# A change to a kernel

A Trainium2 kernel in raw Bass. Each change is traced through the code before it is run; then its result is given, and at the end why.

## The inputs

From the reference program:

~~~python
kernel_name = 'mk_vit_tower_d1_tok_img1024_r4_d2c3ae'
~~~

The reference program's inputs, by name, type and shape:

~~~text
x: float32 [16, 3, 96, 96]
L0_tok_W1: float32 [768, 256]
L0_tok_b1: float32 [256]
L0_tok_W2: float32 [256, 256]
L0_tok_b2: float32 [256]
L0_attn_w_norm_in: float32 [256]
L0_attn_w_norm_out: float32 [256]
L0_attn_router_w1: float32 [256, 128]
L0_attn_router_w2: float32 [128, 3]
L0_attn_router_b2: float32 [3]
L0_attn_ttt_w1: float32 [256, 64]
L0_attn_ttt_b1: float32 [64]
L0_attn_ttt_w2: float32 [64, 32]
L0_attn_ttt_b2: float32 [32]
L0_attn_lambdas: float32 [8]
L0_attn_slr_wq1: float32 [256, 32]
L0_attn_slr_wq2: float32 [256, 32]
L0_attn_slr_wk1: float32 [256, 32]
L0_attn_slr_wk2: float32 [256, 32]
L0_attn_slr_wv: float32 [256, 32]
L0_attn_slr_wo: float32 [32, 256]
L0_attn_slr_lam: float32 []
L0_attn_landmarks: float32 [64, 256]
L0_attn_mix_w: float32 [512, 256]
L0_attn_bus_compress: float32 [256, 128]
L0_attn_bus_expand: float32 [128, 256]
L0_attn_bus_publish: float32 [128, 128]
L0_ffn_W_fc: float32 [1024, 256]
L0_ffn_W_proj: float32 [256, 1024]
~~~

## The kernel

This version passes the check below. Parts that the changes do not touch are left out, as marked.

~~~python
from contextlib import ExitStack
import numpy as np
import concourse.bass as bass
from concourse import mybir
ALU = mybir.AluOpType
ACT = mybir.ActivationFunctionType
F32 = mybir.dt.float32
F32R = mybir.dt.float32r
AX = mybir.AxisListType
P = 128
D = 256
DF = D // P
B = 16
GRID = 6
S = GRID * GRID
T = B * S
PATCH = 16
KP = 3 * PATCH * PATCH // P
# ... lines 19 to 21 left out
F = 1024
MF = F // P
PAIR = 2 * S
NPAIR = B // 2
HALF = 64
# ... lines 27 to 32 left out
G_IMAGES = (10, 6)
G_TILES = (3, 2)
G_FIRST = (0, G_IMAGES[0])
G_TOKENS = tuple(n * S for n in G_IMAGES)
G_AT = (0, G_TOKENS[0])
NG = len(G_IMAGES)
NB = max(G_IMAGES)
NT = sum(G_TILES)
GT = max(G_TOKENS)
TILES = [(g, G_AT[g] + j * (G_TOKENS[g] // G_TILES[g]), G_TOKENS[g] // G_TILES[g])
         for g in range(NG) for j in range(G_TILES[g])]
TILES_OF = [[t for t, tile in enumerate(TILES) if tile[0] == g] for g in range(NG)]
PAIRS_OF = [range(G_FIRST[g] // 2, (G_FIRST[g] + G_IMAGES[g]) // 2) for g in range(NG)]
# ... lines 46 to 49 left out
WC = 512
# ... lines 51 to 84 left out
def build(nc, v_d, pw0_d, pw1_d, a_d, b_d, c_d, f_d, p_d, out_d):
    thresholds = spike_thresholds()
    ctx = ExitStack()
    with ctx:
        def sb(name, shape, dtype=F32):
            return ctx.enter_context(nc.sbuf_tensor(name, shape, dtype))
        def sem(name):
            return ctx.enter_context(nc.semaphore(name))
        W0 = D + G_TOKENS[0]
        FIRST_HALF = D + G_TOKENS[0] // 2
# ... lines 95 to 100 left out
        def patches_of(x, k, g):
            at = k * W0 + D if g == 0 else KP * W0 + k * G_TOKENS[1]
            return x[:, at:at + G_TOKENS[g]]
        hid_hi = pw_hi[:, 0:MF * T].rearrange("p (m n) -> p m n", m=MF)
        hid_lo = pw_lo[:, 0:MF * T].rearrange("p (m n) -> p m n", m=MF)
# ... lines 106 to 110 left out
        wp = pw[:, DF * F:DF * F + MF * D]
        wf_hi, wf_lo = sb("wf_hi", [P, DF * F], F32R), sb("wf_lo", [P, DF * F], F32R)
        wp_hi, wp_lo = sb("wp_hi", [P, MF * D], F32R), sb("wp_lo", [P, MF * D], F32R)
# ... lines 114 to 128 left out
        image_sum = sb("image_sum", [P, NT, B])
# ... lines 130 to 142 left out
        h0 = sb("h0", [P, NT, D])
        stats = sb("stats", [P, NT, 6])
        mv = sb("mv", [P, NT, 2])
        ve = sb("ve", [P, NT, 2])
        rs = sb("rs", [P, NT, 2])
        nm = sb("nm", [P, NT, 2])
        xhat = sb("xhat", [P, NT, D])
        xT = sb("xT", [P, DF, T])
        a = sb("a", [P, NT, D])
        out2 = sb("out2", [P, NT, D])
# ... lines 153 to 157 left out
        Q_AT = [G_AT[g] + g * (HALF - S) for g in range(NG)]
        qs = sb("qs", [2 * DH, T + NG * (HALF - S)])
# ... lines 160 to 176 left out
        arc_m = sb("arc_m", [NB, NG])
        arc_b = sb("arc_b", [NB, NG])
        arc_s = sb("arc_s", [NB, NG])
        arc_r = sb("arc_r", [NB, NG])
        arc_p = sb("arc_p", [NB, NG, SLOTS])
# ... lines 182 to 184 left out
        ssq = sb("ssq", [P, NT])
        rve = sb("rve", [P, NT])
        rr = sb("rr", [P, NT])
        rms = sb("rms", [P, NT, D])
        h1p = sb("h1p", [P, NT, D])
        mean = sb("mean", [P, DF, P], F32R)
        row = sb("row", [P, DX], F32R)
        h1 = h1p
        osum, om, nm1, msum = (sb(n, [P, NT]) for n in ("osum", "om", "nm1", "msum"))
        var2 = sb("var2", [P, NT])
        theta = sb("theta", [P, NUM_STEPS])
        thr = sb("thr", [P, G_TILES[0], NUM_STEPS])
        ve2 = sb("ve2", [P, NT])
        rs2 = sb("rs2", [P, NT])
        cent, yhat = rms, out2
        f_hi, f_lo = sb("f_hi", [P, DF, T], F32R), sb("f_lo", [P, DF, T], F32R)
        relu = sb("relu", [P, NBUF, GT])
        square = sb("square", [P, NBUF, GT])
        count, result = xhat, a
        image_row_f = relu[0:QUAD, 0, :]
        bank = [ctx.enter_context(nc.psum_tensor(f"bank{i}", [P, 512], F32)) for i in range(8)]
# ... lines 206 to 212 stand in the diff
            if t in TILES_OF[0]:
                return bank[XT_BANKS[t] + f][:, 0:P]
            return bank[XT_BANKS[t]][:, f * P:(f + 1) * P]
        ps_qk = [bank[0][:, 0:n] for n in G_TOKENS]
        ps_v = [bank[1 - g][:, g * D:g * D + len(js) * DH].rearrange("p (j d) -> p j d", d=DH)
                for g, js in enumerate(PAIRS_OF)]
        def image_rows(b, n):
            return slice(HALF * (b % 2), HALF * (b % 2) + n)
        BOTH = HALF + S
        ps_lw = bank[1][0:SLOTS + DH, D:2 * D]
        ps_pe = bank[3][:, 512 - DX:512]
        def ps_bus(f):
# ... lines 225 to 231 stand in the diff
            return bank[5][:, 0:B][:, images_of(g)]
        def ps_lg(g):
            return bank[5][:, B:4 * B].rearrange("p (j b) -> p j b", j=3)[:, :, images_of(g)]
        def ps_rexp(g):
            return bank[5][:, REXP_AT:REXP_AT + B][:, images_of(g)]
        def ps_arc(g):
            return bank[4][0:G_IMAGES[g], 0:SLOTS]
        def ps_arct(g):
            return bank[4][0:SLOTS, SLOTS:SLOTS + G_IMAGES[g]]
        def ps_pt(g, i):
            n = len(PAIRS_OF[g])
            if g == 0:
                return bank[i][0:S, 0:n * HALF].rearrange("p (j q) -> p j q", j=n)
            return bank[0][0:S, 0:n * P].rearrange("p (j i q) -> p i j q", i=2, q=HALF)[:, i, :, :]
        def ps_c(g):
            n = len(PAIRS_OF[g])
# ... lines 248 to 254 stand in the diff
        M_AT, ROW_AT, REXP_AT = 64, P, 400
        def ps_o(t):
            b_, at = O_AT[t]
            return bank[b_][:, at:at + D]
        def ps_x(t):
            return bank[X_BANKS[t]][:, 0:DX]
        def ps_m(g, f):
            return bank[BUS_BANKS[g]][:, M_AT + f * NB:M_AT + f * NB + G_IMAGES[g]]
        def ps_xm(f):
            return bank[BUS_BANKS[1]][:, f * G_TOKENS[1]:f * G_TOKENS[1] + D]
        def ps_row(g):
            return bank[BUS_BANKS[g]][:, ROW_AT:ROW_AT + DX]
        def ps_yt(t):
            b_, at = YT_AT[t]
            return bank[b_][:, at:at + D].rearrange("p (f n) -> p f n", f=DF)
        def ps_f(i):
            return bank[FC_BANKS[i % len(FC_BANKS)]][:, 0:G_TOKENS[i // MF]]
        def ps_y(i):
            t, _, cols, b_ = Y_PARTS[i]
            return bank[b_][0:TILES[t][2], 0:cols]
        names = """v_in warm_ready out2_ready row_ready row_taken a_in b_in c_in f_in p_in const_zero
        const_ready pad_ready lam_ready mixs_ready ones_ready weighed_ready msumt_ready w1lo_ready pwhi_ready pwlo_ready half_high
        wfhi_ready wflo_ready wphi_ready wplo_ready z_ready hidden_ready h_ready h0_ready
        stats_ready mv_ready ve_ready rs_ready nm_ready xhat_ready a_ready xt_ready xt_act xt_dve
        lw_ready pe_ready bus_ready lw_taken pe_taken bus_taken qk_ready q_taken k_taken v_ready
        v_taken route_ready r_ready rexp_ready rden_ready rrec_ready rhid_ready lg_ready lg_added
        lg_max lg_shift lg_exp lg_sum lg_gsum lg_rec gate_ready pfull_ready s_ready smax_ready
        sh_ready se_ready ssum_ready srec_ready sfac_ready neg_ready sp_ready probs_ready pt_ready
        pt_taken c_ready c_taken arc_ready arcm_ready arcb_ready arce_ready arcr_ready arcp_ready
# ... lines 284 to 287 left out
        expand_ready theta_ready buslo_ready meanhi_ready rowlo_ready nm1_ready cent_ready msum_ready var2_ready
# ... lines 289 to 329 left out
        def _(pool):
# ... lines 331 to 341 left out
            for g in range(NG):
                at = Q_AT[g] + G_TOKENS[g]
                g_.memset(qs[:, at:at + HALF - S], 0.0).then_inc(s["pad_ready"], 1)
# ... lines 345 to 347 left out
            for g in range(NG):
                t_, n_ = TILES_OF[g][0], TILES[TILES_OF[g][0]][2]
                part = image_sum[:, t_:t_ + G_TILES[g], :]
                g_.affine_select(out=part, in_=part, compare_op=ALU.is_ge, fill=0.0, base=G_AT[g],
                                 pattern=[[n_, G_TILES[g]], [-S, B]],
                                 channel_multiplier=1).then_inc(s["const_zero"], 1)
            pool.wait_ge(s["const_zero"], 4)
            for g in range(NG):
                t_, n_ = TILES_OF[g][0], TILES[TILES_OF[g][0]][2]
                part = image_sum[:, t_:t_ + G_TILES[g], :]
                g_.affine_select(out=part, in_=part, compare_op=ALU.is_ge, fill=0.0, base=S - 1 - G_AT[g],
                                 pattern=[[-n_, G_TILES[g]], [S, B]],
# ... lines 360 to 378 left out
            def ln_power(t):
                n = TILES[t][2]
                pool.wait_ge(s["ve_ready"], t + 1)
                g_.tensor_tensor(rs[0:n, t, :], ve[0:n, t, :], minus_half[0:n, :], ALU.pow).then_inc(s["rs_ready"], 1)
# ... lines 383 to 396 left out
            def ln2_power(t):
                n = TILES[t][2]
                pool.wait_ge(s["ve2_ready"], t - G_TILES[0] + 1)
# ... lines 400 to 408 left out
            def low_part(w, hi, lo, c, n, hi_ready, lo_ready):
                pool.wait_ge(hi_ready, n + 1)
                at = slice(c * WC, (c + 1) * WC)
                g_.tensor_tensor(lo[:, at], w[:, at], hi[:, at].bitcast(F32), ALU.subtract).then_inc(lo_ready, 1)
            def wf_low(n):
                low_part(wf, wf_hi, wf_lo, WF_ORDER[n], n, s["wfhi_ready"], s["wflo_ready"])
            def wp_low(c):
                low_part(wp, wp_hi, wp_lo, c, c, s["wphi_ready"], s["wplo_ready"])
            def hid_low(i):
                g, m = divmod(i, MF)
                pool.wait_ge(s["square_ready"], i + 1)
                pool.wait_ge(s["hidhi_ready"], i + 1)
                g_.tensor_tensor(hid_lo[:, m, group_span(g)], square[:, i % NBUF, 0:G_TOKENS[g]],
                                 hid_hi[:, m, group_span(g)].bitcast(F32),
                                 ALU.subtract).then_inc(s["hidlo_pool"], 1)
            ln_power(0)
            pool.wait_ge(s["esum_ready"], 1)
# ... lines 426 to 433 stand in the diff
            wf_low(2)
            g_.memset(image_row_f, 1.0).then_inc(s["row_zero"], 1)
            pool.wait_ge(s["row_zero"], 1)
            g_.affine_select(out=image_row_f, in_=image_row_f, compare_op=ALU.is_ge, fill=0.0,
                             base=0, pattern=[[1, GT]], channel_multiplier=-S).then_inc(s["row_zero"], 1)
            pool.wait_ge(s["row_zero"], 2)
# ... lines 440 to 445 stand in the diff
            for t in TILES_OF[0]:
                add_residual(t)
            wp_low(0)
            wp_low(1)
            pool.wait_ge(s["probs_ready"], NG)
            wp_low(2)
            hid_low(0)
            hid_low(1)
            wp_low(3)
            hid_low(3)
            hid_low(4)
            rms_power(3)
            rms_power(4)
            hid_low(6)
# ... lines 460 to 462 left out
            for t in TILES_OF[0]:
                scaled_thresholds(t)
            for t in TILES_OF[1]:
                ln2_power(t)
            for i in range(MF, NG * MF):
                if i not in LOW_BY_DVE:
                    hid_low(i)
        @block.scalar
        def _(act):
# ... lines 472 to 476 left out
            for k in range(KP):
                at = slice(k * W0, (k + 1) * W0) if k > 0 else slice(D, FIRST_HALF)
                act.wait_ge(pw0_in[k], 16)
                e.activation(pw_hi[:, at], pw[:, at], ACT.Copy).then_inc(s["pwhi_ready"], 1)
            def patches_high(h):
                n1 = K1 * G_TOKENS[1]
                at = slice(G1 + h * n1, G1 + (h + 1) * n1)
                act.wait_ge(pw1_in[h], 16)
                e.activation(pw_hi[:, at], pw[:, at], ACT.Copy).then_inc(s["pwhi_ready"], 1)
# ... lines 486 to 490 left out
            def normed(t):
                n = TILES[t][2]
                act.wait_ge(s["nm_ready"], t + 1)
                e.activation(xhat[0:n, t, :], h0[0:n, t, :], ACT.Identity, bias=nm[0:n, t, 1:2],
                             scale=rs[0:n, t, 1:2]).then_inc(s["xhat_ready"], 1)
            def layernorm(t):
                n = TILES[t][2]
                e.activation(a[0:n, t, :], h0[0:n, t, :], ACT.Identity, bias=nm[0:n, t, 0:1],
                             scale=rs[0:n, t, 0:1]).then_inc(s["a_ready"], 1)
            def take_xt(t):
                _, t0, n = TILES[t]
                act.wait_ge(s["xt_ready"], t + 1)
                for f in range(1 if t in TILES_OF[0] else DF):
                    last = e.activation(xT[:, f, t0:t0 + n], ps_xt(t, f)[:, 0:n], ACT.Copy,
                                        scale=w_in[:, f:f + 1])
                last.then_inc(s["xt_act"], 1)
# ... lines 507 to 510 left out
            def take_v(g):
                act.wait_ge(s["v_ready"], 2 * (g + 1))
                j0, n = PAIRS_OF[g][0], len(PAIRS_OF[g])
                e.activation(vs[0:BOTH, j0:j0 + n, :], ps_v[g][0:BOTH, :, :],
                             ACT.Copy).then_inc(s["v_taken"], 1)
            def router_hidden(g):
                act.wait_ge(s["r_ready"], 2 * (g + 1))
                e.activation(ps_rexp(g), ps_hid(g), ACT.Exp, scale=-1.0 / S).then_inc(s["rexp_ready"], 1)
            def exps(g):
                j0, n = PAIRS_OF[g][0], len(PAIRS_OF[g])
                act.wait_ge(s["sh_ready"], g + 1)
                e.activation(se[:, :, j0:j0 + n, :], sh[:, :, j0:j0 + n, :], ACT.Exp).then_inc(s["se_ready"], 1)
            def exp_router(g):
                act.wait_ge(s["lg_shift"], g + 1)
                e.activation(ps_lg(g), ps_lg(g), ACT.Exp).then_inc(s["lg_exp"], 1)
# ... lines 526 to 530 left out
            def take_probs(g):
                j0, n = PAIRS_OF[g][0], len(PAIRS_OF[g])
                act.wait_ge(s["pt_ready"], 2 * (g + 1))
                for i in range(2):
                    e.activation(probs_t[i * HALF:i * HALF + S, j0:j0 + n, :], ps_pt(g, i)[:, :, 0:S],
                                 ACT.Copy).then_inc(s["pt_taken"], 1)
# ... lines 537 to 543 left out
            def take_row(g):
                act.wait_ge(s["row_ready"], g + 1)
                e.activation(row[0:HALF, :], ps_row(g)[0:HALF, :], ACT.Copy).then_inc(s["row_taken"], 1)
            def make_h1(t):
                n = TILES[t][2]
                act.wait_ge(s["msum_ready"], t + 1)
                e.activation(h1[0:n, t, :], cent[0:n, t, :], ACT.Identity,
                             bias=msum[0:n, t:t + 1]).then_inc(s["h1_ready"], 1)
            def variance(t):
                n = TILES[t][2]
                act.wait_ge(s["cent_ready"], t + 1)
                act.wait_ge(s["ssq_ready"], NT)
# ... lines 556 to 571 left out
            def wp_high(c):
                high_part(wp, wp_hi, c, s["wphi_ready"])
            def high_part(w, hi, c, ready):
                at = slice(c * WC, (c + 1) * WC)
                e.activation(hi[:, at], w[:, at], ACT.Copy).then_inc(ready, 1)
            def relu_of(i):
                g = i // MF
# ... lines 579 to 582 left out
            def hid_high(i):
                g, m = divmod(i, MF)
# ... lines 585 to 597 left out
            for t in TILES_OF[0]:
                normed(t)
            for t in TILES_OF[0]:
                take_xt(t)
# ... lines 602 to 609 left out
            take_k(0)
            e.activation(loaded[:, 0:1], loaded[:, 1:2], ACT.Exp)
            router_hidden(0)
            act.wait_ge(s["f_in"], 16)
            wf_high(0)
            exps(0)
            act.wait_ge(s["pe_ready"], 1)
            e.activation(pub_exp[:, :], ps_pe, ACT.Copy).then_inc(s["pe_taken"], 1)
            take_v(0)
            normed(3)
            wf_high(1)
            take_xt(3)
            bus_high(0)
            bus_high(1)
            take_probs(0)
# ... lines 625 to 632 stand in the diff
            wp_high(1)
            layernorm(0)
            layernorm(1)
# ... lines 636 to 664 stand in the diff
                variance(t)
            take_row(1)
            for t in TILES_OF[0]:
                make_h1(t)
            variance(3)
            variance(4)
            make_h1(3)
            make_h1(4)
            f_high(3)
            f_high(4)
            for i in range(MF, NG * MF):
                relu_of(i)
                hid_high(i)
            t, c0, cols, _ = Y_PARTS[-1]
            _, t0, n = TILES[t]
# ... lines 680 to 683 left out
        def _(pe):
# ... lines 685 to 689 left out
            def keep_warm(b_, n):
                many = warm[:, :].unsqueeze(1).to_broadcast([P, 512 // P, P])
                for _ in range(n):
                    mm(bank[b_][:, :].rearrange("p (r n) -> p r n", n=P), warm[:, :], many, start=True, stop=True)
            def tokenizer_up(g, ks):
                def high_high(k):
# ... lines 696 to 699 left out
                    elif k == 0:
                        pe.wait_ge(s["pwhi_ready"], KP + 1)
                    elif k == K1:
# ... lines 703 to 705 left out
                def high_low(k):
                    if g == 0:
                        pe.wait_ge(s["pwlo_ready"], k + 1)
                    elif k % K1 == 0:
# ... lines 710 to 726 left out
            def tokenizer_down(t):
                g, t0, n = TILES[t]
                if t == 2:
                    pe.wait_ge(s["hidden_ready"], DF)
                for k in range(DF):
                    pe.wait_ge(s["hidden_ready"], DF * g + k + 1)
                    last = mm(ps_h(t)[0:n, :], hidden[:, k, t0:t0 + n], w2[:, k, :],
                              start=(k == 0), stop=(k == DF - 1))
                last.then_inc(s["h_ready"], 1)
# ... lines 736 to 739 left out
            def transpose_x(t):
                n = TILES[t][2]
                pe.wait_ge(s["xhat_ready"], t + 1)
                if t == 4:
                    pe.wait_ge(s["xt_act"], 4)
                transposes(lambda f: ps_xt(t, f), xhat[:, t, :], n).then_inc(s["xt_ready"], 1)
            def queries_keys(g):
                pe.wait_ge(s["xt_act"], TILES_OF[g][-1] + 1)
                pe.wait_ge(s["xt_dve"], G_TILES[0])
                if g >= 1:
                    pe.wait_ge(s["pt_taken"], 1)
# ... lines 751 to 754 left out
            def values(g):
                for jj, j in enumerate(PAIRS_OF[g]):
                    for k in range(DF):
                        for b in (2 * j, 2 * j + 1):
                            last = mm(ps_v[g][image_rows(b, S), jj, :], xT[:, k, b * S:(b + 1) * S],
                                      wv[:, k, :], start=(k == 0), stop=(k == DF - 1))
                            if j == PAIRS_OF[g][-1] and k == DF - 1:
                                last.then_inc(s["v_ready"], 1)
# ... lines 763 to 776 left out
            def router_up(g):
                pe.wait_ge(s["route_ready"], g + 1)
                for k in range(DF):
                    for h in (slice(0, HALF), slice(HALF, P)):
                        last = mm(ps_hid(g)[h, :], rw1[:, k, h], route[:, k, images_of(g)],
                                  start=(k == 0), stop=(k == DF - 1))
                        if k == DF - 1:
                            last.then_inc(s["r_ready"], 1)
# ... lines 785 to 797 left out
            def arc_transpose(g):
                nb = G_IMAGES[g]
                pe.wait_ge(s["arcp_ready"], g + 1)
                nc.tensor.transpose(ps_arct(g), arc_p[0:nb, g, :], ident[0:nb, 0:nb]).then_inc(s["arct_ready"], 1)
            def transpose_probs(g):
                pe.wait_ge(s["probs_ready"], g + 1)
                pe.wait_ge(s["v_taken"], g + 1)
                for jj, j in enumerate(PAIRS_OF[g]):
                    if g == 0:
                        for i in range(2):
                            at = slice(i * HALF, (i + 1) * HALF)
                            last = nc.tensor.transpose(ps_pt(g, i)[:, jj, :], probs[at, j, :], ident[at, at])
                            if j == PAIRS_OF[g][-1]:
                                last.then_inc(s["pt_ready"], 1)
                    else:
                        last = nc.tensor.transpose(bank[0][0:S, jj * P:(jj + 1) * P], probs[:, j, :], ident[:, :])
                if g == 1:
                    last.then_inc(s["pt_ready"], 2)
            def context(g):
                pe.wait_ge(s["v_taken"], g + 1)
                if g >= 1:
                    pe.wait_ge(s["pfull_ready"], NG)
                pe.wait_ge(s["pt_taken"], 2 * (g + 1))
# ... lines 821 to 827 left out
            def mixer(g, part, tiles=None, ks=range(DF)):
                if part == 1:
                    pe.wait_ge(s["mixs_ready"], DF)
                    pe.wait_ge(s["ssm_ready"], DF * g + ks[-1] + 1)
                for t in tiles or TILES_OF[g]:
                    _, t0, n = TILES[t]
                    for k in ks:
                        left, right = (xT, mix[:, DF + k, :]) if part == 0 else (ssm, mix_ssm[:, k, :])
                        mm(ps_o(t)[0:n, :], left[:, k, t0:t0 + n], right,
                           start=(part == 0 and k == 0 and O_AT[t][1] == 0), stop=False,
                           skip_group_check=True)
            def mixer_end(g):
                pe.wait_ge(s["c_taken"], 2 * (g + 1))
                pe.wait_ge(s["arc_taken"], g + 1)
                for t in TILES_OF[g]:
                    _, t0, n = TILES[t]
                    last = mm(ps_o(t)[0:n, :], comb[:, t0:t0 + n], lmwo_mix[:, :],
                              start=False, stop=True, skip_group_check=True)
                    if t + 1 == NT or O_AT[t + 1][0] != O_AT[t][0]:
                        last.then_inc(s["o_ready"], 1)
            def image_means(g, tiles=None):
                for t in tiles or TILES_OF[g]:
                    pe.wait_ge(s["out2_ready"], t + 1)
                    for f in range(DF):
                        n = TILES[t][2]
                        for h in (slice(0, HALF), slice(HALF, P)):
                            last = mm(ps_m(g, f)[h, :], out2[0:n, t, f * P + h.start:f * P + h.stop],
                                      image_sum[0:n, t, G_FIRST[g]:G_FIRST[g] + G_IMAGES[g]],
                                      start=(t == TILES_OF[g][0] and f == 0), stop=(t == TILES_OF[g][-1]),
                                      skip_group_check=True)
                            if t == TILES_OF[g][-1] and f == DF - 1:
                                last.then_inc(s["m_ready"], 1)
            def image_columns(t):
                n, at = TILES[t][2], TILES[t][1] - G_AT[1]
                pe.wait_ge(s["out2_ready"], t + 1)
                last = transposes(lambda f: ps_xm(f)[:, at:at + P], out2[:, t, :], n)
                if t == TILES_OF[1][-1]:
                    last.then_inc(s["m_ready"], 1)
            def bus_rows(g):
                pe.wait_ge(s["mean_ready"], g + 1)
                pe.wait_ge(s["buslo_ready"], DF)
                for k in range(DF):
                    mm(ps_row(g), mean[:, k, :], bus_lo[:, k, :], start=(k == 0), stop=False)
                    last = mm(ps_row(g), mean[:, k, :], bus_hi[:, k, :], start=False, stop=(k == DF - 1))
                last.then_inc(s["row_ready"], 1)
            def bus_spread(g):
                pe.wait_ge(s["row_base"], 16 * (P // QUAD))
                pe.wait_ge(s["row_taken"], g + 1)
                pe.wait_ge(s["rowlo_ready"], g + 1)
                for t in TILES_OF[g]:
                    _, t0, n = TILES[t]
                    at = t0 - G_AT[g]
                    mm(ps_x(t)[0:n, :], image_row[:, at:at + n], row[:, :],
                       start=True, stop=True).then_inc(s["x_ready"], 1)
            def transpose_y(t):
                n = TILES[t][2]
                if t in TILES_OF[0]:
                    pe.wait_ge(s["cent_ready"], t + 1)
                else:
                    pe.wait_ge(s["yhat_ready"], t - G_TILES[0] + 1)
                source = cent if t in TILES_OF[0] else yhat
                transposes(lambda f: ps_yt(t)[:, f, :], source[:, t, :], n).then_inc(s["yt_ready"], 1)
            def mlp_up(i):
# ... lines 891 to 898 stand in the diff
                elif before >= 0:
                    pe.wait_ge(s["square_ready"], before + 1)
                if g == 0 and m % (MF // 2) == 0:
                    pe.wait_ge(s["wflo_ready"], 2 + 2 * (m // (MF // 2)))
                for k in range(DF):
                    at = slice(k * F + m * P, k * F + (m + 1) * P)
                    mm(ps_f(i), wf_lo[:, at], f_hi[:, k, group_span(g)], start=(k == 0), stop=False)
                    mm(ps_f(i), wf_hi[:, at], f_hi[:, k, group_span(g)], start=False, stop=False)
                if m == 0:
                    pe.wait_ge(s["flo_ready"], TILES_OF[g][-1] + 1)
                for k in range(DF):
                    at = slice(k * F + m * P, k * F + (m + 1) * P)
                    last = mm(ps_f(i), wf_hi[:, at], f_lo[:, k, group_span(g)], start=False, stop=(k == DF - 1))
                last.then_inc(s["fc_ready"], 1)
# ... lines 913 to 921 stand in the diff
                        j = MF * g + m
                        if j in LOW_BY_DVE:
                            pe.wait_ge(s["hidlo_dve"], by_dve(j + 1))
                        else:
                            pe.wait_ge(s["hidlo_pool"], by_pool(j + 1))
                    if m * D % WC == 0 and t == 0:
                        pe.wait_ge(s["wplo_ready"], m * D // WC + 1)
                    at = slice(m * D + c0, m * D + c0 + cols)
                    last = mm_split(ps_y(i), (hid_hi[:, m, t0:t0 + n], hid_lo[:, m, t0:t0 + n]),
                                    (wp_hi[:, at], wp_lo[:, at]), start=(m == 0), stop=(m == MF - 1))
                if ms[-1] == MF - 1:
                    last.then_inc(s["y_ready"], 1)
            pe.wait_ge(s["warm_ready"], 1)
            keep_warm(7, WARM)
# ... lines 936 to 938 left out
            for t in TILES_OF[0]:
                tokenizer_down(t)
            tokenizer_up(1, range(1, 4))
            pe.wait_ge(s["const_ready"], 8)
            transpose_x(0)
            tokenizer_up(1, [4])
            pe.wait_ge(s["h0_ready"], G_TILES[0])
            transpose_x(1)
            tokenizer_up(1, [5])
            transpose_x(2)
            pe.wait_ge(s["b_in"], 16)
            pe.wait_ge(s["c_in"], 16)
            pe.wait_ge(s["xt_dve"], 2)
            for k in range(DF):
                last = mm(ps_lw, lmwo[:, k, :], mix[:, k, :], start=(k == 0), stop=(k == DF - 1))
            last.then_inc(s["lw_ready"], 1)
            queries_keys(0)
            tokenizer_down(3)
# ... lines 957 to 963 stand in the diff
            values(0)
            pe.wait_ge(s["h0_ready"], 4)
            mixer(0, 0, [1])
            router_logits(0)
            pe.wait_ge(s["pe_taken"], 1)
            pe.wait_ge(s["sh_ready"], 1)
            for f in range(DF):
# ... lines 971 to 977 stand in the diff
            transpose_probs(0)
# ... lines 979 to 1036 stand in the diff
            mlp_down(4)
        @block.vector
        def _(dve):
            v = nc.vector
            dve.wait_ge(s["w1first_in"], 16)
            v.tensor_copy(pw_hi[:, 0:D], pw[:, 0:D]).then_inc(s["w1first_hi"], 1)
            dve.wait_ge(pw0_in[0], 16)
            v.tensor_copy(pw_hi[:, FIRST_HALF:W0], pw[:, FIRST_HALF:W0]).then_inc(s["w1first_hi"], 1)
            dve.wait_ge(s["w1first_hi"], 2)
            for k in range(KP):
                dve.wait_ge(s["pwhi_ready"], k + 1)
                at = slice(k * W0 + D, (k + 1) * W0)
                v.tensor_tensor(pw_lo[:, at], pw[:, at], pw_hi[:, at].bitcast(F32),
                                ALU.subtract).then_inc(s["pwlo_ready"], 1)
            n1 = K1 * G_TOKENS[1]
            for h in range(2):
                at = slice(G1 + h * n1, G1 + (h + 1) * n1)
                if h == 0:
                    dve.wait_ge(s["pwhi_ready"], KP + 1)
                else:
                    dve.wait_ge(pw1_in[1], 16)
                    v.tensor_copy(pw_hi[:, at], pw[:, at]).then_inc(s["half_high"], 1)
                    dve.wait_ge(s["half_high"], 1)
                v.tensor_tensor(pw_lo[:, at], pw[:, at], pw_hi[:, at].bitcast(F32),
                                ALU.subtract).then_inc(s["pwlo_ready"], 1)
            def h0_add(t):
                n = TILES[t][2]
                dve.wait_ge(s["h_ready"], t + 1)
                v.tensor_tensor(h0[0:n, t, :], ps_h(t)[0:n, :], b2[0:n, :], ALU.add).then_inc(s["h0_ready"], 1)
            def h0_stats(t):
                n = TILES[t][2]
                dve.wait_ge(s["h0_ready"], t + 1)
                v.bn_stats(stats[0:n, t, :], h0[0:n, t, :]).then_inc(s["stats_ready"], 1)
            def h0_moments(t):
                n = TILES[t][2]
                dve.wait_ge(s["stats_ready"], t + 1)
                v.bn_aggr(mv[0:n, t, :], stats[0:n, t, :]).then_inc(s["mv_ready"], 1)
            def h0_var(t):
                n = TILES[t][2]
                dve.wait_ge(s["mv_ready"], t + 1)
                v.scalar_tensor_tensor(ve[0:n, t, :], var_scale[0:n, :], mv[0:n, t, 1:2], var_shift[0:n, :],
                                       ALU.mult, ALU.add).then_inc(s["ve_ready"], 1)
            def neg_mean(t):
                n = TILES[t][2]
                dve.wait_ge(s["rs_ready"], t + 1)
                v.tensor_scalar(nm[0:n, t, :], rs[0:n, t, :], mv[0:n, t, 0:1], -1.0,
                                ALU.mult, ALU.mult).then_inc(s["nm_ready"], 1)
            def take_xt(t):
                _, t0, n = TILES[t]
                dve.wait_ge(s["xt_ready"], t + 1)
                v.tensor_scalar(xT[:, 1, t0:t0 + n], ps_xt(t, 1)[:, 0:n], w_in[:, 1:2], None,
                                ALU.mult).then_inc(s["xt_dve"], 1)
            def route_of(g):
                for f in range(DF):
                    last = v.tensor_reduce(route[:, f, images_of(g)],
                                           xT[:, f, group_span(g)].rearrange("p (b s) -> p b s", s=S),
                                           AX.X, ALU.add)
                last.then_inc(s["route_ready"], 1)
            def max_scores(g):
                j0, n = PAIRS_OF[g][0], len(PAIRS_OF[g])
                for i in range(2):
                    dve.wait_ge(s["s_ready"], 4 * (g + 1))
                    v.tensor_reduce(smax[:, i, j0:j0 + n], ps_s(g, i), AX.X, ALU.max).then_inc(s["smax_ready"], 1)
            def shift_scores(g):
                j0, n = PAIRS_OF[g][0], len(PAIRS_OF[g])
                for i in range(2):
                    dve.wait_ge(s["smax_ready"], 2 * g + i + 1)
                    last = v.tensor_tensor(sh[:, i, j0:j0 + n, :], ps_s(g, i),
                                           smax[:, i, j0:j0 + n].unsqueeze(2).to_broadcast([P, n, S]),
                                           ALU.subtract)
                last.then_inc(s["sh_ready"], 1)
            def scan(g, f):
                v.tensor_tensor_scan(ssm[:, f, group_span(g)], lam_scan[:, f, 0:G_TOKENS[g]],
                                     xT[:, f, group_span(g)], 0.0, ALU.mult, ALU.add).then_inc(s["ssm_ready"], 1)
            def probs_factors(g):
                j0, n = PAIRS_OF[g][0], len(PAIRS_OF[g])
                dve.wait_ge(s["se_ready"], g + 1)
                v.tensor_reduce(ssum[:, :, j0:j0 + n], se[:, :, j0:j0 + n, :], AX.X, ALU.add).then_inc(s["ssum_ready"], 1)
                dve.wait_ge(s["ssum_ready"], g + 1)
                v.reciprocal(srec[:, :, j0:j0 + n], ssum[:, :, j0:j0 + n]).then_inc(s["srec_ready"], 1)
                dve.wait_ge(s["srec_ready"], g + 1)
                v.tensor_scalar(srec[:, 1, j0:j0 + n], srec[:, 1, j0:j0 + n], neg_lam[:, :], None,
                                ALU.mult).then_inc(s["sfac_ready"], 1)
# ... lines 1120 to 1128 left out
            def router_hidden(g):
# ... lines 1130 to 1175 left out
            def arc_probs(g):
# ... lines 1177 to 1180 left out
                v.tensor_scalar(arc_p[0:nb, g, :], ps_arc(g), arc_r[0:nb, g:g + 1], None,
                                ALU.mult).then_inc(s["arcp_ready"], 1)
# ... lines 1183 to 1212 left out
            def take_mean(g):
                nb = G_IMAGES[g]
                sums = bank[BUS_BANKS[g]][:, M_AT:M_AT + DF * NB].rearrange("p (f b) -> p f b", f=DF)[:, :, 0:nb]
                dve.wait_ge(s["m_ready"], g + 2)
                if g == 1:
                    columns = bank[BUS_BANKS[1]][:, 0:DF * G_TOKENS[1]]
                    sums = bank[BUS_BANKS[1]][:, DF * G_TOKENS[1]:DF * (G_TOKENS[1] + nb)].rearrange("p (f b) -> p f b", f=DF)
# ... lines 1220 to 1234 left out
            def centered(t):
                n = TILES[t][2]
                dve.wait_ge(s["x_ready"], t + 1)
                dve.wait_ge(s["nm1_ready"], t + 1)
                dve.wait_ge(s["h1p_ready"], t + 1)
                v.scalar_tensor_tensor(cent[0:n, t, :], ps_x(t)[0:n, 0:D], nm1[0:n, t:t + 1], h1p[0:n, t, :],
                                       ALU.add, ALU.add).then_inc(s["cent_ready"], 1)
            def token_mean(t):
                n = TILES[t][2]
                dve.wait_ge(s["cent_ready"], t + 1)
                v.tensor_tensor(msum[0:n, t:t + 1], ps_x(t)[0:n, D:D + 1], nm1[0:n, t:t + 1],
                                ALU.subtract).then_inc(s["msum_ready"], 1)
# ... lines 1247 to 1250 left out
            def make_yhat(t):
                n = TILES[t][2]
                dve.wait_ge(s["rs2_ready"], t - G_TILES[0] + 1)
# ... lines 1254 to 1260 left out
            def square_of(i):
                g = i // MF
                dve.wait_ge(s["relu_ready"], i + 1)
                before = i - NBUF
                if before in LOW_BY_DVE:
                    dve.wait_ge(s["hidlo_dve"], by_dve(before + 1))
                elif before >= 0:
                    dve.wait_ge(s["hidlo_pool"], by_pool(before + 1))
                to = ps_f(i) if i in LOW_BY_DVE else square[:, i % NBUF, 0:G_TOKENS[g]]
                v.tensor_tensor(to, ps_f(i), relu[:, i % NBUF, 0:G_TOKENS[g]], ALU.mult).then_inc(s["square_ready"], 1)
            def hid_low(i):
                g, m = divmod(i, MF)
                dve.wait_ge(s["square_ready"], i + 1)
                dve.wait_ge(s["hidhi_ready"], i + 1)
                v.tensor_tensor(hid_lo[:, m, group_span(g)], ps_f(i), hid_hi[:, m, group_span(g)].bitcast(F32),
                                ALU.subtract).then_inc(s["hidlo_dve"], 1)
            def spike_step(i, j):
# ... lines 1278 to 1280 left out
                over = thr[0:n, t, j:j + 1] if t in TILES_OF[0] and j < NUM_STEPS else thresholds[min(j, NUM_STEPS - 1)]
                if j == 0:
                    dve.wait_ge(s["y_ready"], i + 1)
                    dve.wait_ge(s["thr_ready"], min(t + 1, G_TILES[0]))
                    v.tensor_scalar(count_, ps_y(i), over, None,
                                    ALU.is_gt).then_inc(s["count_ready"], 1)
                elif j < NUM_STEPS:
# ... lines 1288 to 1298 left out
            def last_spikes(i):
# ... lines 1300 to 1302 left out
                for j in range(NUM_STEPS + 1):
                    for h in range(2):
                        at = slice(c0 + h * half, c0 + (h + 1) * half)
# ... lines 1306 to 1308 left out
                        count_ = count[0:n, t, at]
# ... lines 1310 to 1313 left out
                        elif j < NUM_STEPS:
# ... lines 1315 to 1317 left out
                        else:
                            dve.wait_ge(s["count_ready"], done + 2 * (j - 1) + h + 1)
                            v.scalar_tensor_tensor(result[0:n, t, at], count_, 1.0 / NUM_STEPS,
                                                   h1[0:n, t, at], ALU.mult, ALU.add).then_inc(s["result_ready"], 1)
            dve.wait_ge(s["v_in"], 16)
            v.tensor_scalar(neg_lam[:, :], slr_lam, -1.0, None, ALU.mult).then_inc(s["neg_ready"], 1)
            dve.wait_ge(s["a_in"], 16)
            dve.wait_ge(s["const_ready"], 8)
            h0_add(0)
            h0_stats(0)
            h0_add(1)
            h0_moments(0)
            h0_var(0)
            h0_stats(1)
            h0_add(2)
            h0_moments(1)
            h0_var(1)
            neg_mean(0)
            h0_stats(2)
            h0_moments(2)
            h0_var(2)
            neg_mean(1)
            neg_mean(2)
            for t in TILES_OF[0]:
                take_xt(t)
            dve.wait_ge(s["xt_act"], G_TILES[0])
            dve.wait_ge(s["xt_dve"], G_TILES[0])
            route_of(0)
            dve.wait_ge(s["lam_ready"], 2 * DF + 1)
            scan(0, 0)
            scan(0, 1)
            h0_add(3)
            h0_stats(3)
            h0_moments(3)
            h0_var(3)
# ... lines 1353 to 1383 stand in the diff
            mixer_out(1)
            mixer_add(0)
# ... lines 1386 to 1425 stand in the diff
            take_mean(1)
            row_low(1)
            spikes(0, 0, 1)
            centered(3)
            centered(4)
            token_mean(3)
            token_mean(4)
            h1_var(3)
            spikes(0, 1, 3)
            h1_var(4)
            make_yhat(3)
            spikes(0, 3, 4)
            make_yhat(4)
            spikes(0, 4)
# ... lines 1440 to 1444 left out
            for i in range(MF, NG * MF):
                square_of(i)
                if i in LOW_BY_DVE:
                    hid_low(i)
                elif later:
# ... lines 1450 to 1493 left out
~~~

## The check

Each version is built for the chip and then run in the instruction-level simulator with its race detector on. The run must end, and the outputs must be finite and agree with the reference within bounds. A version can fail by a data race, a semaphore race, a deadlock, NaN or inf, wrong values, a read of memory that it has not written, or a refusal by the build. The simulator fills memory that was never written with NaN and refuses most reads of bytes that still belong to an earlier tile.

## Change 1, to the kernel above

~~~diff
--- before.py
+++ after.py
@@ -206,7 +206,7 @@
         def ps_z(g, m):
             return bank[2 * g + m][:, 0:G_TOKENS[g]]
         XT_BANKS = [6, 0, 4, 0, 0]
-        H_BANKS = [4, 5, 0, 2, 4]
+        H_BANKS = [4, 5, 0, 2, 0]
         def ps_h(t):
             return bank[H_BANKS[t]][:, 0:D]
         def ps_xt(t, f):
@@ -225,7 +225,8 @@
             return bank[6 + f][:, 0:DX]
         def ps_s(g, i):
             n = len(PAIRS_OF[g])
-            return bank[6 + i][:, 0:n * S].rearrange("p (j k) -> p j k", j=n)
+            b_, at = (6 + i, 0) if g == 0 else (5, 64 + i * n * S)
+            return bank[b_][:, at:at + n * S].rearrange("p (j k) -> p j k", j=n)
         def images_of(g):
             return slice(G_FIRST[g], G_FIRST[g] + G_IMAGES[g])
         def ps_hid(g):
@@ -248,7 +249,7 @@
             return bank[(4, 5)[g]][:, 0:n * S].rearrange("p (j q) -> p j q", j=n)
         O_AT = [(3, 0), (2, 0), (2, D), (1, 0), (1, D)]
         Y_PARTS = [(0, 0, D, 4), (1, 0, D, 5), (2, 0, D, 1), (3, 0, D, 0), (4, 0, D, 4)]
-        X_BANKS = [2, 6, 3, 1, 7]
+        X_BANKS = [2, 6, 3, 6, 7]
         YT_AT = [(7, 0), (4, 0), (0, 0), (0, 0), (2, 0)]
         FC_BANKS = [6, 2, 3, 7]
         BUS_BANKS = [3, 0]
@@ -426,8 +427,7 @@
             g_.tensor_scalar(emean[:, :], esum[:, :], -1.0 / D, None, ALU.mult).then_inc(s["emean_ready"], 1)
             for t in TILES_OF[0][1:]:
                 ln_power(t)
-            for t in TILES_OF[1]:
-                ln_power(t)
+            ln_power(3)
             pool.wait_ge(s["probs_ready"], 1)
             wf_low(0)
             wf_low(1)
@@ -440,6 +440,7 @@
             g_.affine_select(out=image_row_f, in_=image_row_f, compare_op=ALU.is_ge, fill=0.0,
                              base=S - 1, pattern=[[-1, GT]], channel_multiplier=S).then_inc(s["row_zero"], 1)
             g_.memset(mean[:, :, :].bitcast(F32), 0.0).then_inc(s["pad_ready"], 1)
+            ln_power(4)
             for t in TILES_OF[0]:
                 rms_power(t)
             wf_low(3)
@@ -625,8 +626,6 @@
             exp_router(0)
             exp_arc(0)
             wf_high(2)
-            normed(4)
-            take_xt(4)
             wf_high(3)
             act.wait_ge(s["p_in"], 16)
             wp_high(0)
@@ -636,29 +635,33 @@
             squares(0)
             squares(1)
             squares(2)
+            normed(4)
+            layernorm(2)
+            take_xt(4)
+            wp_high(2)
             take_q(1)
             take_k(1)
-            layernorm(2)
-            wp_high(2)
+            take_row(0)
+            take_v(1)
             exp_arc(1)
-            take_row(0)
-            exps(1)
-            router_hidden(1)
-            take_v(1)
             f_high(0)
             f_high(1)
             f_high(2)
             wp_high(3)
-            layernorm(3)
-            layernorm(4)
             for i in range(MF):
                 relu_of(i)
-                if i == 2:
+                if i == 0:
+                    exps(1)
+                    router_hidden(1)
+                if i == 3:
+                    exp_router(1)
+                if i == 4:
                     take_probs(1)
                 hid_high(i)
                 if i == 0:
-                    exp_router(1)
-                if i == 4:
+                    layernorm(3)
+                    layernorm(4)
+                if i == 5:
                     squares(3)
                     squares(4)
             for t in TILES_OF[0]:
@@ -891,8 +894,8 @@
                 g, m = divmod(i, MF)
                 if m == 0:
                     pe.wait_ge(s["fhi_ready"], TILES_OF[g][-1] + 1)
-                if m == 0 and g == 0:
-                    pe.wait_ge(s["msum_ready"], G_TILES[0])
+                if m == 0:
+                    pe.wait_ge(s["msum_ready"], TILES_OF[g][-1] + 1)
                 before = i - len(FC_BANKS)
                 if before in LOW_BY_DVE:
                     pe.wait_ge(s["hidlo_dve"], by_dve(before + 1))
@@ -913,9 +916,7 @@
             def mlp_down(i, ms=range(MF)):
                 t, c0, cols, _ = Y_PARTS[i]
                 g, t0, n = TILES[t]
-                if ms[0] == 0 and i == 2:
-                    pe.wait_ge(s["msum_ready"], 4)
-                elif ms[0] == 0 and i >= 4:
+                if ms[0] == 0 and i >= 4:
                     pe.wait_ge(s["result_ready"], i - 3)
                 for m in ms:
                     if t == TILES_OF[g][0]:
@@ -957,7 +958,6 @@
             router_up(0)
             pe.wait_ge(s["pad_ready"], 1 + NG)
             scores(0)
-            tokenizer_down(4)
             pe.wait_ge(s["expand_ready"], 2)
             mm(ps_pe, publish_t, expand_x[:, :], start=True, stop=True).then_inc(s["pe_ready"], 1)
             pe.wait_ge(s["lw_taken"], 1)
@@ -971,7 +971,6 @@
                 mm(ps_bus(f), compress_t[:, f * P:(f + 1) * P], pub_exp[:, :],
                    start=True, stop=True).then_inc(s["bus_ready"], 1)
             transpose_x(3)
-            pe.wait_ge(s["h0_ready"], NT)
             arc_logits(0)
             mixer(0, 0, [0])
             pe.wait_ge(s["xt_act"], 4)
@@ -979,58 +978,59 @@
             mixer(0, 1, [0, 1])
             context(0)
             arc_transpose(0)
+            mixer(0, 0, [2])
+            pe.wait_ge(s["pt_taken"], 1)
+            tokenizer_down(4)
+            mixer(0, 1, [2])
+            mixer_end(0)
+            mixer(1, 0, [3])
+            image_means(0, [0])
             pe.wait_ge(s["pt_taken"], 2)
             transpose_x(4)
-            mixer(0, 0, [2])
-            mixer(0, 1, [2])
-            mixer_end(0)
+            image_means(0, [1, 2])
+            bus_rows(0)
             queries_keys(1)
+            mixer(1, 0, [4])
+            pe.wait_ge(s["h0_ready"], NT)
             arc_logits(1)
-            router_up(1)
-            mixer(1, 0, [3])
+            bus_spread(0)
             scores(1)
-            image_means(0, [0])
-            mixer(1, 0, [4], [0])
-            image_means(0, [1, 2])
-            mixer(1, 0, [4], [1])
-            bus_rows(0)
+            values(1)
             mixer(1, 1, [3], [0])
-            values(1)
-            pe.wait_ge(s["sh_ready"], 2)
-            bus_spread(0)
-            mixer(1, 1, [3], [1])
             transpose_y(0)
             mixer(1, 1, [4], [0])
+            pe.wait_ge(s["arcp_ready"], NG)
             transpose_y(1)
             pe.wait_ge(s["v_taken"], NG)
             transpose_y(2)
-            mixer(1, 1, [4], [1])
+            mixer(1, 1, [3, 4], [1])
             for i in range(MF):
                 mlp_up(i)
                 if i == 0:
+                    arc_transpose(1)
+                    pe.wait_ge(s["sh_ready"], 2)
+                    router_up(1)
+                if i == 2:
                     router_logits(1)
-                if i == 1:
-                    arc_transpose(1)
-                if i == 2:
+                if i == 3:
                     transpose_probs(1)
-                if i == 3:
+                if i == 4:
                     context(1)
-                if i == 4:
+                if i == 5:
                     mixer_end(1)
-            mlp_down(0, range(5))
+            mlp_down(0)
             image_columns(3)
             image_columns(4)
-            mlp_down(0, range(5, MF))
-            mlp_down(1, range(1))
+            mlp_down(1, range(4))
             bus_rows(1)
-            mlp_down(1, range(1, 4))
+            mlp_down(1, range(4, 7))
             bus_spread(1)
-            mlp_down(1, range(4, MF))
-            mlp_down(2, range(3))
+            mlp_down(1, range(7, MF))
+            mlp_down(2, range(4))
             transpose_y(3)
-            mlp_down(2, range(3, 4))
+            mlp_down(2, range(4, 5))
             transpose_y(4)
-            mlp_down(2, range(4, MF))
+            mlp_down(2, range(5, MF))
             for i in range(MF, 2 * MF):
                 mlp_up(i)
             mlp_down(3)
@@ -1353,31 +1353,27 @@
             max_scores(0)
             neg_mean(3)
             shift_scores(0)
-            h0_add(4)
+            dve.wait_ge(s["neg_ready"], 1)
             router_hidden(0)
-            h0_stats(4)
-            dve.wait_ge(s["neg_ready"], 1)
             probs_factors(0)
-            h0_moments(4)
-            h0_var(4)
             make_probs(0)
             router_shift(0)
             arc_shift(0)
-            neg_mean(4)
             router_sums(0)
             router_gates(0)
             arc_probs(0)
             dve.wait_ge(s["pad_ready"], 1 + NG)
             gated_context(0)
             gated_arc(0)
-            dve.wait_ge(s["xt_act"], NT)
+            h0_add(4)
             bus_low(0)
+            h0_stats(4)
+            h0_moments(4)
+            h0_var(4)
             bus_low(1)
-            scan(1, 0)
-            route_of(1)
             dve.wait_ge(s["b_in"], 16)
             rms_arg(0)
-            scan(1, 1)
+            neg_mean(4)
             rms_arg(1)
             mixer_out(0)
             rms_arg(2)
@@ -1386,40 +1382,44 @@
             mixer_out(2)
             mixer_add(1)
             mixer_add(2)
+            take_mean(0)
+            dve.wait_ge(s["xt_act"], NT)
+            scan(1, 0)
+            scan(1, 1)
             arc_shift(1)
-            take_mean(0)
-            max_scores(1)
-            shift_scores(1)
             row_low(0)
             arc_probs(1)
             for t in TILES_OF[0]:
                 centered(t)
             for t in TILES_OF[0]:
                 token_mean(t)
+            max_scores(1)
             for t in TILES_OF[0]:
                 f_low(t)
+            shift_scores(1)
+            route_of(1)
+            square_of(0)
+            probs_factors(1)
             router_hidden(1)
-            probs_factors(1)
+            square_of(1)
             make_probs(1)
+            square_of(2)
             router_shift(1)
-            square_of(0)
-            square_of(1)
+            hid_low(2)
+            square_of(3)
             router_sums(1)
             router_gates(1)
-            square_of(2)
+            square_of(4)
             gated_context(1)
             gated_arc(1)
-            hid_low(2)
-            square_of(3)
-            square_of(4)
+            square_of(5)
+            hid_low(5)
             rms_arg(3)
             rms_arg(4)
-            square_of(5)
             mixer_out(3)
-            hid_low(5)
             mixer_out(4)
+            square_of(6)
             mixer_add(3)
-            square_of(6)
             mixer_add(4)
             square_of(7)
             hid_low(7)
~~~

### Trace

1. The hunks, in order.
- H_BANKS[4] moves from bank 4 to bank 0.
- ps_s(1, i) moves from banks 6 and 7 to bank 5, at column 64+i*108.
- X_BANKS[3] moves from bank 1 to bank 6.
- Pool: ln_power(4) is moved behind the image_row_f and mean memsets.
- ACT: normed(4), take_xt(4), layernorm(2..4), take_row(0), take_v(1), exps(1), router_hidden(1), exp_router(1), take_probs(1) and squares(3,4) are reordered.
- mlp_up waits msum_ready 3 or 5 at m==0. mlp_down(2) loses its wait for msum_ready 4.
- PE: tokenizer_down(4), the mixers, values(1), scores(1), router_up(1), arc_transpose(1) and the mlp_down splits are reordered. An arcp_ready NG wait is added, and the sh_ready 2 wait moves behind mlp_up(0).
- DVE: matching reorder of h0_add(4), scans, scores, squares and hid_low.

2. Does tokenizer_down(4) overwrite bank 0 while it is being read? ps_pt(0,0) is in bank 0. context(0), issued earlier, waits `pt_taken` >= 2, so both take_probs(0) copies are complete. transpose_x(4) reuses bank 0 only after xhat_ready 5, which follows normed(4), nm_ready 5, ve_ready 5 and h0_add(4). The bank is closed on both sides.

3. Can PE hang at image_means(0,[0]), which now precedes transpose_x(4)? It needs out2_ready 1. DVE reaches mixer_add(0) after neg_mean(4), which needs rs_ready 5. Pool's ln_power(4) needs ve_ready 5, from h0_add(4) and the already issued tokenizer_down(4). Pool first passes wf_low(2), needing wfhi_ready 3, and ACT's wf_high(2) is well before normed(4). rms_arg(0) needs squares(0), also before normed(4). No cycle. image_means(0,[1,2]) needs layernorm(2), placed before take_xt(4), and transpose_x(4) is issued before it. DVE takes the mean before its xt_act NT wait.

4. mixer(1,0,[3]) opens bank 1 with start=True. Its old contents included ps_pt(0,1), closed by pt_taken 2, ps_v[0], closed by v_taken, and ps_lw, closed by lw_taken. Tile 4 at (1,D) uses start=False and relies on cleared bits. Tile 3 has 216/2=108 rows, reaching all four quadrants, and no printed PE write with a start falls in bank 1 before mixer(1,0,[4]). values(1) is in bank 0, columns 256..447. The bits hold.

5. Bank 5 sums: hid 0..15, lg 16..63, scores 64..171 and 172..279, rexp 400..415. There is no column overlap. Earlier group 0 accesses end before gated_context(0), whose c_taken was awaited in mixer_end(0). Afterwards router_up(1) has start=True in the bank, but PE waits sh_ready 2 first, so DVE has finished both score reads. context(1) uses columns 0..107 after pfull_ready NG, behind the gates.

6. Do the two score halves conflict inside TensorE? qs has 2*DH partitions, so i=0 and i=1 may use different row tiles. The Trainium skill's PSUM page says two TensorE writes from different row tiles of one tiling mode into one bank and quadrant collide on the chip. The old layout had separate banks 6+i. The body of scores is left out, so the operands' start partitions and any wait between the halves cannot be read. This remains a possible fault and not a proven one.

7. Bank 6 and bank 7 without the sh_ready wait before bus_spread(0): ps_s(1) no longer lives there. ps_x(1) in bank 6 follows bus_low(0), since bus_rows(0) waits buslo_ready 2. transpose_y(0) in bank 7 follows the same wait. X(2) in bank 3 follows row_taken 1 and rowlo_ready 1.

8. ps_x(3) in bank 6 follows mlp_up(4)'s output. mlp_down(0) runs over all eight blocks first, and its hidlo waits put square_of(4) behind PE; block 7's DVE reads of bank 7 close before ps_x(4). The next writer of bank 6 is mlp_up(8), now held by msum_ready 5, after centered(3) and token_mean(3). mlp_down(2) in bank 1 now meets only the ps_o(3) and ps_o(4) reads, ended by out2_ready 5 in image_columns. The removed wait is no longer needed.

9. Bank 4: arc_logits(1) follows c_taken 2 and arc_taken 1. transpose_y(1) writes 0..255 after arcp_ready 2. Is that a cycle? exp_arc(1) on ACT follows take_v(1), which needs values(1). PE issues values(1) first, behind bus_spread(0). That needs take_row(0), ahead of take_v(1), and row_low(0), behind arc_shift(1), whose logits are issued before bus_spread. No cycle. arc_transpose(1) follows mlp_up(0), which waits fhi_ready 3 and flo_ready 3, so bank 4 has been read.

10. The interleaved MLP, first trips: relu_of(0) precedes exps(1). DVE has shift_scores(1) and route_of(1) before square_of(0), so router_up(1) proceeds. ACT's router_hidden(1) releases hid_high(0). Pool needs probs_ready 2 before hid_low(0); make_probs(1) comes before square_of(2), so a buffer wait there is satisfiable.

11. Middle trips: router_logits(1) follows mlp_up(2). DVE's router_shift(1) is before square_of(3), and ACT's exp_router(1) is after relu_of(3), whose mlp_up(3) has no FC predecessor. transpose_probs(1) follows it. mlp_up(4) needs square_ready 1. take_probs(1) after relu_of(4) feeds context(1), whose pfull needs router_gates(1), ahead of square_of(4). gated_context(1) is before square_of(5), and mlp_up(5) follows context(1). No hang.

12. Last trips: mixer_end(1) follows mlp_up(5) and needs c_taken 4, given before square_of(5). rms_arg(3) follows hid_low(5), and squares(3) follows hid_high(5). Pool's rms_power(3) follows hid_low(4). mlp_up(6) is issued after mixer_end(1), so square_of(6), behind mixer_out(4), can finish. Layernorms 3 and 4 at i==0 feed mixer_add(3,4) in increasing count.

13. Weighing: the orders and bank hand-overs that are printed all close. The riskiest new access is the bank 5 score pair: sh_ready 2 closes it against DVE, while the row-tile question rests on left-out lines. If it fails, a PSUM bank conflict is the likely form. The forecast is a pass with moderate confidence.

Verdict before the run: it passes the check (chance of passing: 62 in 100).

### Result

The version failed with a data race.

~~~text
PsumBankConflict: PSUM bank conflict (core 0): PE WRITE(bank5) and the earlier PE WRITE(bank5) both use PSUM bank 5, partitions 0-31, and nothing orders them: the earlier instruction is PE instruction #218 and engine PE is only synchronized with PE instructions through #214. PSUM collision: two Tensor Engine matmuls from different row tiles (stationary operands at SBUF partitions 0 and 32, tiling mode 32x64) write the same PSUM bank quadrant (partitions 0-63 and 0-63) without ordering. The PE array runs different row tiles of one tiling mode concurrently; on trn2 this is NRT error 1004 (PSUM_COLLISION) at 4 or more fp32 columns per matmul and silently wrong sums at 1-2 columns.
Prior Instruction I-813 :  PE Matmult wait:S[buslo_ready]>=2 out=[dt.float32@bank5_set+64:[[512, 64], [1, 36]]] in=[dt.float32@ks_set+360:[[576, 32], [1, 36]], dt.float32@qs_set+388:[[632, 32], [1, 64]]] start_tensor_calc=True stop_tensor_calc=True tile_size=(32, 64) tile_position=(0, 0) 
Current Instruction I-815 :  PE Matmult out=[dt.float32@bank5_set+172:[[512, 64], [1, 36]]] in=[dt.float32@ks_set+18792:[[576, 32], [1, 36]], dt.float32@qs_set+20612:[[632, 32], [1, 64]]] start_tensor_calc=True stop_tensor_calc=True tile_size=(32, 64) tile_position=(32, 0) 
~~~

## Trying a fix

Step 6 names this fault. The `ks`/`qs` operands start at partition 0 for I-813 (column 64, half 0) and at 32 for I-815 (column 172, half 1). Both write bank 5. Half 1 moves to bank 0, with its reads closed before `transpose_y(2)`.

~~~diff
--- before.py
+++ after.py
@@ -226,5 +226,5 @@
         def ps_s(g, i):
             n = len(PAIRS_OF[g])
-            b_, at = (6 + i, 0) if g == 0 else (5, 64 + i * n * S)
+            b_, at = (6 + i, 0) if g == 0 else ((5, 64), (0, 0))[i]
             return bank[b_][:, at:at + n * S].rearrange("p (j k) -> p j k", j=n)
         def images_of(g):
@@ -1003,4 +1003,5 @@
             transpose_y(1)
             pe.wait_ge(s["v_taken"], NG)
+            pe.wait_ge(s["sh_ready"], 2)
             transpose_y(2)
             mixer(1, 1, [3, 4], [1])
@@ -1395,7 +1396,7 @@
                 token_mean(t)
             max_scores(1)
+            shift_scores(1)
             for t in TILES_OF[0]:
                 f_low(t)
-            shift_scores(1)
             route_of(1)
             square_of(0)
~~~

The halves now write banks 5 and 0. Columns 0..107 miss `ps_v[1]` at 256..447. `transpose_y(2)` waits for `sh_ready` 2, and `shift_scores(1)` moves ahead of `f_low`, which needs that transpose, so no cycle forms. Bank 0 must be free of `take_k(1)` before the scores and of `take_v(1)` before `max_scores(1)`; both likely follow from waits in left-out lines of `scores` and `arc_probs`. That is the main risk, and a pass is expected. Chance of passing: 80 in 100.

The patched version passed the check.

The run confirms that splitting the halves over banks 5 and 0, with the `sh_ready` wait, passes; it was not run on a chip. This cures the fault. It gives up overlap: `transpose_y(2)` and every `f_low` now follow `shift_scores(1)`, leaving the later `sh_ready` 2 wait redundant. "`ps_v[1]` at 256..447" is likely 256..351, since the 32-row operands suggest DH = 32. What frees bank 0 around the scores was guessed from left-out lines.

## Why change 1 failed

The rule that decides the case is on the Trainium skill's PSUM page: different row tiles of one tiling mode may not write one bank and quadrant at the same time, and software must order them. Disjoint columns do not help. Before the change, `bank[6 + i]` protected these lines by giving each half its own bank. On a chip, 36 columns per matmul are above the threshold of 4, so the skill page reports error 1004.

The trace in hindsight. Step 6 asked the right question and quoted the right rule, then left it as "a possible fault and not a proven one", and step 13 turned it into a forecast of a pass. The printed code leaned the other way. `qs = sb("qs", [2 * DH, ...` stacks two blocks over partitions. `smax[:, i, ...]` and `srec[:, 1, ...]` scaled by `neg_lam` show that `i` selects one of two score sets, while `image_rows` selects the image. The passing `bank[6 + i]` split exactly that index. Only a wait or an explicit drain between the halves in the left-out lines of `scores` could have ordered them, and the message shows no wait on I-815.

Step 5 checked column overlap and the order against DVE, and step 13 again cited `sh_ready` 2, which orders nothing between these two PE writes.

Step 4's columns 256..447 for `values(1)` assume DH = 64, where the message's operands make 32 likely. Its bank conclusion is unaffected, and in the patched version the half in columns 0..107 of bank 0 stays clear of `ps_v[1]` either way.

To carry over. When a change merges PSUM outputs that had a bank each, check whether their matmuls take operands from different start partitions: disjoint columns and a wait towards the reader that comes after both writes do not order two row tiles of one tiling mode writing one bank and quadrant.
